# A change to a kernel

A Trainium2 kernel in Tile for eight cores. Each change is traced through the code before it is run; then its result is given, and at the end why.

## The inputs

From the reference program:

~~~python
kernel_name = 'mk_sandwich_d1_jaxref_r2_a9e720'
_drawn_inputs = setup_float32
def setup_float32(seed: int=0):
    np.random.seed(seed)
    _w = jnp.asarray
    def _L0_attn_setup():
        import jax, jax.numpy as jnp
        import numpy as np
        H = 16
        W = 128
        NEG = -1000000000.0
        key = jax.random.key(0)
        k1, k2 = jax.random.split(key)
        x = jax.random.normal(k1, (4, 2048, 512), dtype=jnp.float32)
        w_qkv = jax.random.normal(k2, (512, 1536), dtype=jnp.float32) * 0.02
        return {'x': x, 'w_qkv': w_qkv}
    _L0_attn_in = _L0_attn_setup()
    def _L0_ffn_setup():
        import jax, jax.numpy as jnp
        import numpy as np
        B, S, H, F, E = (8, 1024, 512, 2048, 8)
        INIT_LAMBDA = 0.2
        key = jax.random.key(0)
        ks = jax.random.split(key, 12)
        std = 0.02
        return {'hidden_states': jax.random.normal(ks[0], (B, S, H), jnp.float32), 'gate_w1': jax.random.normal(ks[1], (H, H), jnp.float32) * 0.01, 'gate_b1': jnp.zeros((H,), jnp.float32), 'gate_w2': jax.random.normal(ks[2], (E, H), jnp.float32) * 0.01, 'gate_b2': jnp.full((E,), INIT_LAMBDA, jnp.float32), 'W1': jax.random.normal(ks[3], (F, H), jnp.float32) * std, 'b1': jax.random.normal(ks[4], (F,), jnp.float32) * std, 'W2': jax.random.normal(ks[5], (H, F), jnp.float32) * std, 'b2': jax.random.normal(ks[6], (H,), jnp.float32) * std, 'TW1': jax.random.normal(ks[7], (E, F, H), jnp.float32) * std, 'Tb1': jax.random.normal(ks[8], (E, F), jnp.float32) * std, 'TW2': jax.random.normal(ks[9], (E, H, F), jnp.float32) * std, 'Tb2': jax.random.normal(ks[10], (E, H), jnp.float32) * std}
    _L0_ffn_in = _L0_ffn_setup()
    _d = {'L0_attn_x': _L0_attn_in['x'], 'L0_attn_w_qkv': _L0_attn_in['w_qkv'], 'L0_ffn_gate_w1': _L0_ffn_in['gate_w1'], 'L0_ffn_gate_b1': _L0_ffn_in['gate_b1'], 'L0_ffn_gate_w2': _L0_ffn_in['gate_w2'], 'L0_ffn_gate_b2': _L0_ffn_in['gate_b2'], 'L0_ffn_W1': _L0_ffn_in['W1'], 'L0_ffn_b1': _L0_ffn_in['b1'], 'L0_ffn_W2': _L0_ffn_in['W2'], 'L0_ffn_b2': _L0_ffn_in['b2'], 'L0_ffn_TW1': _L0_ffn_in['TW1'], 'L0_ffn_Tb1': _L0_ffn_in['Tb1'], 'L0_ffn_TW2': _L0_ffn_in['TW2'], 'L0_ffn_Tb2': _L0_ffn_in['Tb2']}
    _x0 = _d['L0_attn_x']
    _d['L0_attn_x'] = jax.random.normal(jax.random.fold_in(jax.random.key(0), 1), (4, 2048, 512), dtype=_x0.dtype)
    del _x0
    return _d
def setup_float32(seed=0):
    import zlib
    import numpy as np
    out = dict(_drawn_inputs(seed))
    spreads = {'L0_ffn_gate_b1': (0.0, 0.737), 'L0_ffn_gate_b2': (0.20000000298023224, 0.2)}
    factors = {'L0_ffn_gate_w1': 3.548, 'L0_ffn_Tb1': 4.153, 'L0_ffn_Tb2': 2.72}
    for name, (base, spread) in spreads.items():
        noise = np.random.default_rng([zlib.crc32(name.encode()), seed]).standard_normal(out[name].shape)
        drawn = base * np.exp(spread * noise) if base else spread * noise
        out[name] = jnp.asarray(drawn.astype(out[name].dtype))
    for name, factor in factors.items():
        out[name] = (out[name] * factor).astype(out[name].dtype)
    return out
def setup_inputs():
    return {k: jnp.asarray(v).astype(jnp.bfloat16) for k, v in setup_float32(0).items()}
~~~

## The kernel

This version passes the check below.

~~~python
from concourse import bass, mybir
from concourse.masks import make_identity
import concourse.tile as tile
BF = mybir.dt.bfloat16
F32 = mybir.dt.float32
ACT = mybir.ActivationFunctionType
ALU = mybir.AluOpType
AX = mybir.AxisListType
from concourse.libnrt import PhysicalAddress, get_dma_mask_from_physical, logical_to_physical_core_id
EPS = 1e-5
def phys_core(arm, rank):
    return logical_to_physical_core_id(arm.logical - arm.logical % 8 + rank, arm.node_id_4 & 1, trn_type="TRN2")
def input_shard_spec():
    c8 = ("core_a", "core_b", "hbm")
    return {
        "L0_attn_x": (("core_a", "core_b"), None, None),
        "L0_ffn_W1": (c8, None),
        "L0_ffn_W2": (None, c8),
        "L0_ffn_TW1": (None, c8, None),
        "L0_ffn_TW2": (None, None, c8),
    }
def kernel(tc, ins, outs):
    nc = tc.nc
    out = outs[0]
    x = ins["L0_attn_x"]
    P = 128
    SC = 32 ** -0.5
    ET = mybir.EngineType
    PE, AC, DV, PL = ET.PE, ET.Activation, ET.DVE, ET.Pool
    from contextlib import ExitStack
    with ExitStack() as es:
        pp = es.enter_context(tc.tile_pool(name="persist", bufs=1))
        big = es.enter_context(tc.tile_pool(name="big", bufs=2))
        sm = es.enter_context(tc.tile_pool(name="small", bufs=6))
        wk = es.enter_context(tc.tile_pool(name="work", bufs=2))
        W1r = pp.tile([P, 2, 8, 4, 128], BF, name="W1r")
        W2r = pp.tile([P, 2, 8, 512], BF, name="W2r")
        wq = W1r[:].rearrange("p a r k f -> p (a r k f)")[:, 0:6144].rearrange("p (k n) -> p k n", k=4)
        pst = ExitStack()
        psS = pst.enter_context(tc.tile_pool(name="psS", bufs=5, space=bass.MemoryType.PSUM))
        psM = pst.enter_context(tc.tile_pool(name="psM", bufs=3, space=bass.MemoryType.PSUM))
        pid = nc.sync.partition_id()
        half = pid % 2
        x1 = pp.tile([P, 9, 512], BF, name="x1")
        wv = ins["L0_attn_w_qkv"][:, :].rearrange("(k p) n -> p k n", p=P)
        for k in range(2):
            nc.scalar.dma_start(out=wq[:, k, 0:1024], in_=wv[:, k, 0:1024])
        for j in range(9):
            off = (half * (15 - 2 * j) + j) * 128
            nc.sync.dma_start(out=x1[:, j], in_=x[0, bass.ds(off, 128), :])
            if j == 2:
                for k in range(2, 4):
                    nc.sync.dma_start(out=wq[:, k, 0:1024], in_=wv[:, k, 0:1024])
            if j == 5:
                nc.sync.dma_start(out=wq[:, :, 1024:1536], in_=wv[:, :, 1024:1536])
        gw1T = pp.tile([P, 4, 512], BF, name="gw1T")
        nc.sync.dma_start_transpose(out=gw1T[:], in_=ins["L0_ffn_gate_w1"][:, :])
        w2n = pp.tile([8, 512], BF, name="w2n")
        nc.sync.dma_start(out=w2n[:], in_=ins["L0_ffn_gate_w2"][:, :])
        b2c = pp.tile([8, 1], BF, name="b2c")
        nc.sync.dma_start(out=b2c[:], in_=ins["L0_ffn_gate_b2"][:].rearrange("(p o) -> p o", o=1))
        bn = pp.tile([4, 128], BF, name="bn")
        nc.sync.dma_start(out=bn[:], in_=ins["L0_ffn_gate_b1"][:].rearrange("(a b) -> a b", b=128))
        tb1 = pp.tile([9, 2048], BF, name="tb1")
        nc.sync.dma_start(out=tb1[0:8], in_=ins["L0_ffn_Tb1"][:, :])
        nc.sync.dma_start(out=tb1[8:9], in_=ins["L0_ffn_b1"][:].rearrange("(a b) -> a b", a=1))
        tb2 = pp.tile([9, 512], BF, name="tb2")
        nc.sync.dma_start(out=tb2[0:8], in_=ins["L0_ffn_Tb2"][:, :])
        nc.sync.dma_start(out=tb2[8:9], in_=ins["L0_ffn_b2"][:].rearrange("(a b) -> a b", a=1))
        tw1 = big.tile([P, 16, 512], BF, tag="big", name="tw1")
        tw2 = big.tile([P, 32, 256], BF, tag="big", name="tw2")
        w1n = pp.tile([P, 2, 512], BF, name="w1n")
        w2m = pp.tile([P, 4, 256], BF, name="w2m")
        nc.sync.dma_start(out=w1n[:], in_=ins["L0_ffn_W1"][:, :].rearrange("(k p) n -> p k n", p=P))
        nc.sync.dma_start(out=w2m[:], in_=ins["L0_ffn_W2"][:, :].rearrange("(k p) n -> p k n", p=P))
        def LD(e):
            if e < 8:
                nc.sync.dma_start(out=tw1[16 * e:16 * e + 16], in_=ins["L0_ffn_TW1"][e].rearrange("(g f) h -> f g h", f=16))
            else:
                e -= 8
                nc.sync.dma_start(out=tw2[16 * e:16 * e + 16], in_=ins["L0_ffn_TW2"][e].rearrange("(g h) f -> h g f", h=16))
        ident = pp.tile([P, P], BF, name="ident")
        make_identity(nc, ident[:])
        nhalf = pp.tile([P, 1], F32, name="nhalf")
        nc.gpsimd.memset(nhalf[:], -0.5)
        onec = pp.tile([P, 1], F32, name="onec")
        nc.gpsimd.memset(onec[:], 1.0)
        gmask = pp.tile([P, 16], F32, name="gmask")
        ex8 = pp.tile([8, 8, 16], BF, name="ex8")
        w2rep = pp.tile([P, 4, P], BF, name="w2rep")
        gb1 = pp.tile([P, 4], F32, name="gb1")
        gb1n = pp.tile([P, 4], F32, name="gb1n")
        xh2T = pp.tile([P, 4, 1024], BF, name="xh2T")
        hp = pp.tile([P, 4, 5], F32, name="hp")
        hs = pp.tile([P, 4], BF, name="hs")
        hsf = pp.tile([P, 4], F32, name="hsf")
        hsall = pp.tile([P, 8, 4], BF, name="hsall")
        ri = pp.tile([P, 8, 16], F32, name="ri")
        idr = ident[:].unsqueeze(1).broadcast_to([P, 4, 128])
        def mm_tile(shape, dt):
            return psM.tile(shape, dt, tag="mm", name="mm")
        def prep_first(_):
            nc.vector.tensor_reduce(out=gmask[:], in_=ident[:].rearrange("p (e f) -> p f e", f=16), axis=AX.X, op=ALU.add)
            nc.vector.tensor_copy(out=ex8[:], in_=ident[0:8, 0:8].unsqueeze(2).broadcast_to([8, 8, 16]))
        def prep_misc():
            e8 = ex8[:].rearrange("p a b -> p (a b)")
            pw = mm_tile([P, 4, 128], F32)
            for ob in range(4):
                nc.tensor.matmul(pw[:, ob], w2n[:, ob * 128:(ob + 1) * 128], e8, start=True, stop=True)
            nc.vector.tensor_scalar_mul(out=w2rep[:], in0=pw[:], scalar1=1.0 / 2048)
            pb = mm_tile([P, 4], BF)
            nc.tensor.transpose(pb[:], bn[:], ident[0:4, 0:4])
            nc.vector.tensor_copy(out=gb1[:], in_=pb[:])
            nc.vector.tensor_scalar_mul(out=gb1n[:], in0=gb1[:], scalar1=-1.0)
            for o, cn in enumerate((384.0, 512.0, 0.0, 128.0)):
                nc.vector.tensor_scalar_mul(out=hp[:, o, 2:3], in0=gb1[:, o:o + 1], scalar1=cn)
        def ln_stats(src):
            st = sm.tile([P, 6], F32, tag="bnst", name="bnst")
            nc.vector.bn_stats(out=st[:], in_=src)
            return ln_rest(st[:])
        def ln_rest(st):
            ag = sm.tile([P, 2], F32, tag="bnag", name="bnag")
            nc.vector.bn_aggr(out=ag[:], in_=st)
            ve = sm.tile([P, 1], F32, tag="ve", name="ve")
            nc.vector.tensor_scalar_add(out=ve[:], in0=ag[:, 1:2], scalar1=EPS)
            rs = sm.tile([P, 1], F32, tag="rs", name="rs")
            nc.gpsimd.tensor_tensor(out=rs[:], in0=ve[:], in1=nhalf[:, 0:1], op=ALU.pow)
            return ag[:, 0:1], rs[:]
        def ln_apply(dst, src, m, rs, eng=nc.vector):
            eng.tensor_scalar(out=dst, in0=src, scalar1=m, scalar2=rs, op0=ALU.subtract, op1=ALU.mult)
        def WU(n):
            wt = mm_tile([P, 4, 128], F32)
            for _ in range(n):
                nc.tensor.matmul(wt[:], ident[:], idr, start=True, stop=True)
        with tc.tile_pool(name="attn", bufs=1) as pa, tc.manual_schedule(engines={PE, AC, DV, PL, ET.SP}):
            QT = pa.tile([P, 4, 1024], BF, name="QT")
            KT = pa.tile([P, 4, 1280], BF, name="KT")
            V = pa.tile([P, 10, 16, 33], BF, name="V")
            nc.gpsimd.memset(V[:, 1:10, :, 32:33], 1.0)
            xT = [pa.tile([P, 4, 384], BF, name=f"xT{c}") for c in range(3)]
            xh = {}
            blk = {}
            dmy = sm.tile([1, 8], F32, tag="dmy", name="dmy")
            st1 = {}
            def As(w):
                st1[w] = ln_stats(x1[:, w])
            def Ap(w):
                xh[w] = wk.tile([P, 512], BF, tag="xh", bufs=5, name="xh")
                ln_apply(xh[w][:], x1[:, w], *st1[w], eng=nc.gpsimd if w >= 6 else nc.vector)
            def T(w):
                c, i = divmod(w, 3)
                if c:
                    nc.sync.dma_start_transpose(out=xT[c][:, :, i * 128:(i + 1) * 128], in_=xh[w][:])
                    return
                pt = mm_tile([P, 4, 128], BF)
                for k in range(4):
                    nc.tensor.transpose(pt[:, k], xh[w][:, k * 128:(k + 1) * 128], ident[:])
                nc.scalar.copy(out=xT[c][:, :, i * 128:(i + 1) * 128], in_=pt[:])
            def QK(c, g, which):
                dst, col = ((QT, 0), (KT, 512))[which]
                n = 384 if (c < 2 or which) else 256
                ps = mm_tile([P, 512], F32)
                for k in range(4):
                    nc.tensor.matmul(ps[:, :n], wq[:, k, col + g * 128:col + (g + 1) * 128], xT[c][:, k, :n], start=(k == 0), stop=(k == 3))
                e = nc.scalar.copy if (c == 0 and which) else nc.vector.tensor_copy
                o = c * 384 + which * 128
                e(out=dst[:, g, o:o + n], in_=ps[:, :n])
            def VV(w):
                c, i = divmod(w, 3)
                ps = mm_tile([P, 512], F32)
                for k in range(4):
                    nc.tensor.matmul(ps[:], xT[c][:, k, i * 128:(i + 1) * 128], wq[:, k, 1024:1536], start=(k == 0), stop=(k == 3))
                (nc.scalar.copy if w < 3 else nc.vector.tensor_copy)(out=V[:, w + 1, :, 0:32], in_=ps[:].rearrange("p (h e) -> p h e", e=32))
            def s_tiles():
                t = [psS.tile([P, 512], F32, tag="sc", name="sc") for _ in range(4)]
                return t, [pa.tile([P, 1024], BF, tag="PT", bufs=22, name="PT") for _ in range(2)]
            def s_exp(ps, pt):
                for r, a in enumerate(ps):
                    nc.scalar.activation(out=pt[r // 2][:, (r % 2) * 512:(r % 2) * 512 + 512], in_=a[:], func=ACT.Exp, scale=SC)
            def D1(w, gp):
                q0 = max(w - 1, 0)
                ps, pt = s_tiles()
                for gg in range(2):
                    for r in range(4):
                        g, o = gp * 2 + gg, (r % 2) * 512 + gg * 256
                        nc.tensor.matmul(ps[r][:, gg * 256:gg * 256 + 256], KT[r * 32:r * 32 + 32, g, (w + 1) * 128:(w + 2) * 128], QT[r * 32:r * 32 + 32, g, q0 * 128:q0 * 128 + 256], start=True, stop=True)
                        for q in range(2):
                            blk[(w, q0 + q, g * 4 + r)] = pt[r // 2][:, o + q * 128:o + (q + 1) * 128]
                s_exp(ps, pt)
            def D2(w, n):
                ps, pt = s_tiles()
                for g in range(4):
                    for r in range(4):
                        o = (r % 2) * 512 + g * 128
                        nc.tensor.matmul(ps[r][:, g * 128:g * 128 + 128], KT[r * 32:r * 32 + 32, g, (w + 1) * 128:(w + 2) * 128], QT[r * 32:r * 32 + 32, g, n * 128:(n + 1) * 128], start=True, stop=True)
                        blk[(w, n, g * 4 + r)] = pt[r // 2][:, o:o + 128]
                s_exp(ps, pt)
            att = {}
            xh2 = {}
            def PV(n, hf):
                ks = [w for w in (n - 1, n, n + 1) if w >= 0]
                if hf == 0:
                    att[n] = wk.tile([P, 512], BF, tag="att", bufs=3, name="att")
                ps = mm_tile([P, 8, 33], F32)
                for hh in range(8):
                    h = hf * 8 + hh
                    for w in ks:
                        nc.tensor.matmul(ps[:, hh], blk[(w, n, h)], V[:, w + 1, h], start=(w == ks[0]), stop=(w == ks[-1]))
                norm(n, hf, ps)
            def norm(n, hf, ps):
                r = ri[:, n, hf * 8:hf * 8 + 8]
                nc.vector.reciprocal(out=r, in_=ps[:, :, 32])
                nc.vector.tensor_tensor(out=att[n][:, hf * 256:(hf + 1) * 256].rearrange("p (h e) -> p h e", e=32), in0=ps[:, :, 0:32], in1=r.unsqueeze(2).broadcast_to([P, 8, 32]), op=ALU.mult)
            st2 = {}
            def L1(n):
                st2[n] = ln_stats(att[n][:])
            half_st = {}
            def LH(n, hf):
                if hf == 0:
                    half_st[n] = sm.tile([P, 2, 6], F32, tag="bnst2", name="bnst2")
                nc.vector.bn_stats(out=half_st[n][:, hf], in_=att[n][:, hf * 256:(hf + 1) * 256])
                if hf == 1:
                    st2[n] = ln_rest(half_st[n][:])
            def L2(n):
                y = wk.tile([P, 512], BF, tag="y", name="y")
                ln_apply(y[:], att[n][:], *st2[n], eng=nc.gpsimd if n < 4 else nc.vector)
                (nc.gpsimd if n < 6 else nc.vector).tensor_tensor(out=x1[:, n], in0=x1[:, n], in1=y[:], op=ALU.add)
                if n >= 6:
                    st2[n] = ln_stats(x1[:, n])
            def LS(n):
                st2[n] = ln_stats(x1[:, n])
            def L3(n):
                xh2[n] = wk.tile([P, 512], BF, tag="xh2", bufs=4, name="xh2")
                ln_apply(xh2[n][:], x1[:, n], *st2[n])
            def T3(n):
                if n < 5:
                    nc.sync.dma_start_transpose(out=xh2T[:, :, n * 128:(n + 1) * 128], in_=xh2[n][:])
                    return
                if n == 7:
                    for e, k0 in ((nc.scalar.copy, 0), (nc.vector.tensor_copy, 2)):
                        pt = mm_tile([P, 2, 128], BF)
                        for k in range(2):
                            nc.tensor.transpose(pt[:, k], xh2[n][:, (k0 + k) * 128:(k0 + k + 1) * 128], ident[:])
                        e(out=xh2T[:, k0:k0 + 2, n * 128:(n + 1) * 128], in_=pt[:])
                    return
                pt = mm_tile([P, 4, 128], BF)
                for k in range(4):
                    nc.tensor.transpose(pt[:, k], xh2[n][:, k * 128:(k + 1) * 128], ident[:])
                nc.scalar.copy(out=xh2T[:, :, n * 128:(n + 1) * 128], in_=pt[:])
            cnt = pp.tile([P, 1], F32, name="cnt")
            okn = pp.tile([1, 1], mybir.dt.int32, name="okn")
            pfl = []
            def FL(k):
                if k == 0:
                    t1 = wk.tile([P, 128], F32, tag="fl", bufs=2, name="fl")
                    t2 = wk.tile([P, 128], F32, tag="fl", bufs=2, name="fl")
                    rr = ri[:].rearrange("p n h -> p (n h)")
                    nc.vector.tensor_scalar(out=t1[:], in0=rr, scalar1=1e-20, scalar2=None, op0=ALU.is_ge)
                    nc.vector.scalar_tensor_tensor(out=t2[:], in0=rr, scalar=1e20, in1=t1[:], op0=ALU.is_le, op1=ALU.mult, accum_out=cnt[:])
                elif k == 1:
                    pfl.append(mm_tile([1, 1], F32))
                    nc.tensor.matmul(pfl[0][:], cnt[:], onec[:], start=True, stop=True)
                else:
                    nc.vector.tensor_copy(out=okn[:], in_=pfl[0][:])
            def HS(_):
                nc.vector.tensor_reduce(out=hsf[:], in_=hp[:, :, 0:4], axis=AX.X, op=ALU.add)
            gcol = (0, 1, 3, 4)
            def G(c, o):
                t0, n = ((0, 384), (384, 256), (640, 256), (896, 128))[c]
                ps = mm_tile([P, 384], F32)
                for k in range(4):
                    nc.tensor.matmul(ps[:, :n], gw1T[:, k, o * 128:(o + 1) * 128], xh2T[:, k, t0:t0 + n], start=(k == 0), stop=(k == 3))
                gj = wk.tile([P, 384], BF, tag="gj", name="gj")
                if (c == 0 and o < 2) or (c == 3 and o % 2):
                    nc.vector.tensor_scalar(out=gj[:, :n], in0=ps[:, :n], scalar1=gb1n[:, o:o + 1], scalar2=0.0, op0=ALU.max, op1=ALU.add, accum_out=hp[:, o, gcol[c]:gcol[c] + 1])
                else:
                    nc.scalar.activation(out=gj[:, :n], in_=ps[:, :n], func=ACT.Relu, bias=gb1[:, o:o + 1], accum_out=hp[:, o, gcol[c]:gcol[c] + 1])
            def DG(w):
                nc.scalar.activation(out=dmy[:], in_=gb1[0:1, 0:1].broadcast_to([1, 8]), func=ACT.Gelu_apprx_tanh)
            env = dict(As=As, Ap=Ap, L1=L1, LH=LH, HS=HS, FL=FL, WU=WU, PMa=prep_first, L2=L2, L3=L3, LS=LS, DG=DG, T=T, QK=QK, VV=VV, D1=D1, D2=D2, PV=PV, T3=T3, G=G, LD=LD, PM=prep_misc)
            def run(text):
                for tok in text.split():
                    name, *a = tok.split(":")
                    if name == "QKb":
                        c, g = map(int, a)
                        QK(c, g, 0)
                        QK(c, g, 1)
                    else:
                        env[name](*map(int, a))
            def slow():
                for n in range(8):
                    off = (half * (15 - 2 * n) + n) * 128
                    nc.sync.dma_start(out=x1[:, n], in_=x[0, bass.ds(off, 128), :])
                nc.vector.tensor_copy(out=KT[:, :, 0:128], in_=KT[:, :, 128:256])
                nc.gpsimd.memset(V[:, 0], 0.0)
                nc.gpsimd.memset(hp[:, :, 0:4], 0.0)
                hq = pp.tile([P, 4], F32, name="hq")
                at = pp.tile([P, 512], BF, name="at")
                xo = pp.tile([P, 512], BF, name="xo")
                qg = pp.tile([P, 128], BF, name="qg")
                kg = pp.tile([P, 384], BF, name="kg")
                with tc.For_i(0, 8) as n:
                    with tc.For_i(0, 4) as g:
                        po = mm_tile([P, 4, 33], F32)
                        nc.vector.tensor_copy(out=qg[:], in_=QT[:, bass.ds(g, 1), bass.ds(n * 128, 128)].rearrange("p a t -> p (a t)"))
                        nc.vector.tensor_copy(out=kg[:], in_=KT[:, bass.ds(g, 1), bass.ds(n * 128, 384)].rearrange("p a t -> p (a t)"))
                        for r in range(4):
                            ps = psS.tile([P, 384], F32, tag="sc", name="ssc")
                            nc.tensor.matmul(ps[:], qg[r * 32:r * 32 + 32], kg[r * 32:r * 32 + 32], start=True, stop=True)
                            mx = sm.tile([P, 1], F32, tag="mx", name="mx")
                            nc.vector.tensor_reduce(out=mx[:], in_=ps[:], axis=AX.X, op=ALU.max)
                            nm = sm.tile([P, 1], F32, tag="nm", name="nm")
                            nc.vector.tensor_scalar_mul(out=nm[:], in0=mx[:], scalar1=-SC)
                            e = pa.tile([P, 1024], BF, tag="PT", bufs=22, name="e")
                            nc.scalar.activation(out=e[:, 0:384], in_=ps[:], func=ACT.Exp, scale=SC, bias=nm[:])
                            pt = mm_tile([P, 3, 128], BF)
                            for i in range(3):
                                nc.tensor.transpose(pt[:, i], e[:, i * 128:(i + 1) * 128], ident[:])
                            eT = pa.tile([P, 1024], BF, tag="PT", bufs=22, name="eT")
                            nc.vector.tensor_copy(out=eT[:, 0:384], in_=pt[:].rearrange("p a b -> p (a b)"))
                            for i in range(3):
                                nc.tensor.matmul(po[:, r], eT[:, i * 128:(i + 1) * 128], V[:, bass.ds(n + i, 1), bass.ds(g * 4 + r, 1)], start=(i == 0), stop=(i == 2))
                        rc = sm.tile([P, 4], F32, tag="rc", name="rc")
                        nc.vector.reciprocal(out=rc[:], in_=po[:, :, 32])
                        nc.vector.tensor_tensor(out=at[:, bass.ds(g * 128, 128)].rearrange("p (h e) -> p h e", e=32), in0=po[:, :, 0:32], in1=rc[:].unsqueeze(2).broadcast_to([P, 4, 32]), op=ALU.mult)
                    xn = x1[:, bass.ds(n, 1)].rearrange("p a f -> p (a f)")
                    m, rs = ln_stats(at[:])
                    ln_apply(xo[:], at[:], m, rs)
                    nc.vector.tensor_tensor(out=xn, in0=xn, in1=xo[:], op=ALU.add)
                    m, rs = ln_stats(xn)
                    ln_apply(xo[:], xn, m, rs)
                    pt = mm_tile([P, 4, 128], BF)
                    for k in range(4):
                        nc.tensor.transpose(pt[:, k], xo[:, k * 128:(k + 1) * 128], ident[:])
                    nc.vector.tensor_copy(out=xh2T[:, :, bass.ds(n * 128, 128)], in_=pt[:])
                with tc.For_i(0, 7) as n:
                    for o in range(4):
                        ps = mm_tile([P, 128], F32)
                        for k in range(4):
                            nc.tensor.matmul(ps[:], gw1T[:, k, o * 128:(o + 1) * 128], xh2T[:, k, bass.ds(n * 128, 128)], start=(k == 0), stop=(k == 3))
                        gj = wk.tile([P, 384], BF, tag="gj", name="gj")
                        nc.scalar.activation(out=gj[:, 0:128], in_=ps[:], func=ACT.Relu, bias=gb1[:, o:o + 1], accum_out=hq[:, o:o + 1])
                    nc.vector.tensor_tensor(out=hp[:, :, 0], in0=hp[:, :, 0], in1=hq[:], op=ALU.add)
                for o in (1, 3):
                    nc.vector.tensor_scalar_mul(out=hp[:, o, 2:3], in0=gb1[:, o:o + 1], scalar1=128.0)
            run("""
            PMa:0 As:0 As:1 Ap:0 WU:17 T:0 WU:3 As:2 Ap:1 T:1 WU:3 Ap:2 T:2 WU:4 QKb:0:0 QKb:0:1 As:3
            D1:0:0 As:4 QKb:0:2 Ap:3 QKb:0:3 T:3
            D1:0:1 Ap:4 As:5 VV:0 T:4
            D1:1:0 VV:1 Ap:5 T:5 As:6 Ap:6
            D1:1:1 VV:2 QK:1:0:0 As:7 Ap:7 QK:1:1:0
            D2:1:2 QK:1:2:0 QK:1:3:0 PV:0:0 As:8 Ap:8
            D1:2:0 PV:0:1 QK:1:0:1 L1:0 T:6 T:7 T:8
            D1:2:1 QK:1:1:1 L2:0 QK:1:2:1 PM LD:0 LD:1
            D2:2:3 PV:1:0 PV:1:1 QK:1:3:1 LS:0 LD:2 LD:3
            D1:3:0 L1:1 VV:3
            D1:3:1 L3:0 L2:1 VV:4 T3:0 LD:4 LD:5
            D2:3:4 PV:2:0 PV:2:1 LS:1 LD:6
            D1:4:0 L1:2 QK:2:0:0 L3:1 VV:5
            D1:4:1 L2:2 QK:2:1:0 QK:2:2:0 T3:1 LD:7 LD:8
            D2:4:5 PV:3:0 PV:3:1 LS:2 QK:2:3:0
            D1:5:0 L1:3 QK:2:0:1 L3:2 QK:2:1:1 T3:2 LD:9 LD:10
            D1:5:1 L2:3 QK:2:2:1 VV:6
            D2:5:6 PV:4:0 PV:4:1 LS:3
            D1:6:0 L1:4 QK:2:3:1 VV:7 L3:3 T3:3 LD:11 LD:12
            D1:6:1 L2:4 VV:8 G:0:0
            D1:7:0 LS:4 PV:5:0 PV:5:1
            D1:7:1 L1:5 PV:6:0 L3:4 T3:4 LD:13 LD:14 LD:15 G:0:1
            D2:6:7 L2:5 PV:6:1 L1:6
            D2:8:7 LS:5 L2:6 G:0:2 G:0:3 PV:7:0 LH:7:0 PV:7:1 LH:7:1 L3:5 L3:6 G:1:0 G:1:1 G:1:2 T3:5 T3:6 G:1:3 L2:7 FL:0 G:2:0 G:2:1 G:2:2
            FL:1 L3:7 FL:2 T3:7 G:2:3
            """)
            okv = nc.values_load(okn[:], min_val=0, max_val=16384)
            with tc.If(okv < 16384, preferred_fallthrough_block=False):
                slow()
            HS(0)
            for o in range(4):
                G(3, o)
            nc.vector.tensor_tensor(out=hs[:], in0=hsf[:], in1=hp[:, :, 4], op=ALU.add)
            DG(0)
        pst.close()
        with tc.tile_pool(name="ffn", bufs=1) as pf, tc.tile_pool(name="psF", bufs=8, space=bass.MemoryType.PSUM, reuse_waits="tile") as psF:
            stage = pf.tile([P, 8, 8, 512], BF, name="stage")
            def f_tile(shape, dt=F32):
                return psF.tile(shape, dt, tag="f", name="f")
            def s_buf(i):
                return stage[:, 4 + i].rearrange("p (b t) (k f) -> p b t k f", t=2, k=4)
            with tc.collective(replica_groups=[list(range(8))], shared_outs=[hsall[:], W1r[:], W2r[:]], sems=5) as cc:
                s = cc.sems
                inc = cc.remote_dma_broadcast_einops(hsall[:], hs[:], remote_sem=s[0], repeat="R p f -> S p R f")
                cc.wait_inc(s[0], inc, acquire=[hsall[:]])
                def m_tile(wt, fb, u, warm=0):
                    hbs = [(u * 2 + i, f_tile([P, 4, 128])) for i in range(2)]
                    for hb, ps in hbs:
                        lhs = w1n[:, fb, hb * 128:(hb + 1) * 128] if wt == 0 else w2m[:, hb, fb * 128:(fb + 1) * 128]
                        for _ in range(warm):
                            nc.tensor.matmul(ps[:], lhs, idr, start=True, stop=True)
                        warm = 0
                        nc.tensor.matmul(ps[:], lhs, idr, start=True, stop=False)
                    return hbs
                def m_add(wt, fb, hbs, S):
                    for hb, ps in hbs:
                        for q in range(8):
                            lhs = tw1[:, fb * 8 + q, hb * 128:(hb + 1) * 128] if wt == 0 else tw2[:, hb * 8 + q, fb * 128:(fb + 1) * 128]
                            nc.tensor.matmul(ps[:, :, q * 16:(q + 1) * 16], lhs, G[:], start=False, stop=(q == 7))
                        (nc.vector.tensor_copy if hb == 1 else nc.scalar.copy)(out=S[:, :, 0, hb], in_=ps[:])
                        nc.vector.tensor_copy(out=S[:, :, 1, hb], in_=S[:, :, 0, hb])
                def m_send(wt, fb, S):
                    dst = (W1r[:, fb].rearrange("p r k f -> p r (k f)"), W2r[:, fb])[wt]
                    sem = s[1 + wt * 2 + fb]
                    inc = cc.remote_dma_broadcast_einops(dst, S.rearrange("p b t k f -> p (b t) (k f)"), remote_sem=sem, rearrange="R P S F -> S P R F")
                    cc.wait_inc(sem, inc, acquire=[dst])
                with tc.manual_schedule(engines={PE, AC, DV}):
                    pg = f_tile([P, 4])
                    t00 = [m_tile(0, 0, u) for u in range(2)]
                    t01 = [m_tile(0, 1, 0, warm=0)]
                    nc.tensor.matmul(pg[:], ex8[:].rearrange("p a b -> p (a b)"), b2c[:].broadcast_to([8, 4]), start=True, stop=False)
                    hv = hsall[:].rearrange("p (b t) o -> p t o b", t=2)
                    for t in range(2):
                        for ob in range(4):
                            nc.tensor.matmul(pg[:], w2rep[:, ob], hv[:, t, ob], start=False, stop=(t == 1 and ob == 3))
                    G = pp.tile([P, 4, 16], BF, name="G")
                    nc.vector.tensor_tensor(out=G[:], in0=gmask[:].unsqueeze(1).broadcast_to([P, 4, 16]), in1=pg[:].unsqueeze(2).broadcast_to([P, 4, 16]), op=ALU.mult)
                    go = pp.tile([9, P], BF, name="go")
                    nc.gpsimd.memset(go[:], 1.0)
                    vb = nc.vector.partition_id() // 2
                    S00 = s_buf(0)
                    for hbs in t00:
                        m_add(0, 0, hbs, S00)
                    m_send(0, 0, S00)
                    pg8 = f_tile([8, 4])
                    nc.tensor.matmul(pg8[:], ident[0:8, 0:8], b2c[:].broadcast_to([8, 4]), start=True, stop=False)
                    for t in range(2):
                        for ob in range(4):
                            nc.tensor.matmul(pg8[:], w2rep[:, ob].rearrange("p (e f) -> p f e", f=16)[:, 0], hv[:, t, ob], start=False, stop=(t == 1 and ob == 3))
                    g8 = pp.tile([8, 4], F32, name="g8")
                    nc.vector.tensor_copy(out=g8[:], in_=pg8[:])
                    nc.vector.tensor_copy(out=go[0:8, :], in_=g8[:, bass.ds(vb, 1)].broadcast_to([8, P]))
                    t01.append(m_tile(0, 1, 1))
                    S01 = s_buf(1)
                    for hbs in t01:
                        m_add(0, 1, hbs, S01)
                    m_send(0, 1, S01)
                    pmb = f_tile([P, 16])
                    for fb in range(16):
                        nc.tensor.matmul(pmb[:, fb:fb + 1], tb1[:, fb * 128:(fb + 1) * 128], go[:, 0:1], start=True, stop=True)
                    mb1 = pp.tile([P, 16], F32, name="mb1")
                    nc.vector.tensor_copy(out=mb1[:], in_=pmb[:])
                    t10 = [m_tile(1, 0, u) for u in range(2)]
                    S10 = s_buf(2)
                    for hbs in t10:
                        m_add(1, 0, hbs, S10)
                    m_send(1, 0, S10)
                    pb2 = f_tile([P, 512])
                    nc.tensor.matmul(pb2[:], go[:], tb2[:], start=True, stop=True)
                    mb2 = pp.tile([P, 512], BF, name="mb2")
                    t11 = [m_tile(1, 1, u) for u in range(2)]
                    S11 = s_buf(3)
                    for hbs in t11:
                        m_add(1, 1, hbs, S11)
                    m_send(1, 1, S11)
                    nc.vector.tensor_copy(out=mb2[:], in_=pb2[:])
            with tc.collective(replica_groups=[list(range(8))], shared_outs=[stage[:]], sems=8) as cc, tc.manual_schedule(engines={PE}):
                s = cc.sems
                uT = [big.tile([P, 16, 512], BF, tag="big", name="uT") for _ in range(2)]
                for fb in range(2):
                    for c in range(2):
                        for R in range(8):
                            ps = f_tile([P, 512])
                            for k in range(4):
                                nc.tensor.matmul(ps[:], W1r[:, fb, R, k], xh2T[:, k, c * 512:(c + 1) * 512], start=(k == 0), stop=(k == 3))
                            nc.scalar.activation(out=uT[c][:, fb * 8 + R], in_=ps[:], func=ACT.Gelu_apprx_tanh, bias=mb1[:, R * 2 + fb:R * 2 + fb + 1])
                for j in range(8):
                    c, t = divmod(j, 4)
                    lhs = [(uT[c][:, fb * 8 + R, t * 128:(t + 1) * 128], fb, R) for fb in range(2) for R in range(8)]
                    y = wk.tile([P, 512], BF, tag="y", name="y")
                    if j < 7:
                        ps = f_tile([P, 512])
                        for i, (l, fb, R) in enumerate(lhs):
                            nc.tensor.matmul(ps[:], l, W2r[:, fb, R], start=(i == 0), stop=(i == 15))
                        z = wk.tile([P, 512], F32, tag="z", name="z")
                        nc.vector.tensor_tensor(out=z[:], in0=ps[:], in1=mb2[:], op=ALU.add)
                        m, rs = ln_stats(z[:])
                        ln_apply(y[:], z[:], m, rs)
                    else:
                        st = sm.tile([P, 2, 6], F32, tag="bnst2", name="bnst2")
                        zz = []
                        for hf in range(2):
                            cs = slice(hf * 256, hf * 256 + 256)
                            ps = f_tile([P, 256])
                            nc.tensor.matmul(ps[:], go[:], tb2[:, cs], start=True, stop=False)
                            for i, (l, fb, R) in enumerate(lhs):
                                nc.tensor.matmul(ps[:], l, W2r[:, fb, R, cs], start=False, stop=(i == 15))
                            nc.vector.bn_stats(out=st[:, hf], in_=ps[:])
                            zz.append((cs, ps))
                        m, rs = ln_rest(st[:])
                        for cs, ps in zz:
                            ln_apply(y[:, cs], ps[:], m, rs)
                    ot = stage[:, j, 0]
                    nc.vector.tensor_tensor(out=ot, in0=x1[:, j], in1=y[:], op=ALU.add)
                    for arm in tc.SwitchCoreId([mybir.EngineType.Pool, mybir.EngineType.SP], n=256):
                        rank = arm.logical % 8
                        src = phys_core(arm, rank)
                        dst = phys_core(arm, 0)
                        pa = PhysicalAddress.from_phys(dst)
                        if rank:
                            cc.remote_dma(stage[:, j, rank], ot, remote_sem=s[j], pid=pa.pnc, routing_id=pa.rid, dma_engine_mask=get_dma_mask_from_physical(src, dst))
                        else:
                            if j == 0:
                                cc.wait_entry_barrier(synchronizes=[])
                            n = sum(bin(get_dma_mask_from_physical(phys_core(arm, r), dst)).count("1") for r in range(1, 8))
                            cc.wait_inc(s[j], n, acquire=[stage[:, j]])
                            for t2 in range(2):
                                jj = 15 - j if t2 else j
                                nc.sync.dma_start(out=out[:, jj * 128:(jj + 1) * 128, :].rearrange("b p f -> p b f"), in_=stage[:, j].rearrange("p (b t) f -> p t b f", t=2)[:, t2])
~~~

## The check

Each version is built for the chip and then run in the instruction-level simulator with its race detector on. The run must end, and the outputs must be finite and agree with the reference within bounds. A version can fail by a data race, a semaphore race, a deadlock, NaN or inf, wrong values, a read of memory that it has not written, or a refusal by the build. The simulator fills memory that was never written with NaN and refuses most reads of bytes that still belong to an earlier tile. Tile gives a tile its slot at its first write; tiles of one tag take their slots in the order in which the code first writes them, while other ready work may be reordered; a deadlock over slots is found when the kernel is built.

## Change 1, to the kernel above

~~~diff
--- before.py
+++ after.py
@@ -92,9 +92,11 @@
         gb1n = pp.tile([P, 4], F32, name="gb1n")
         xh2T = pp.tile([P, 4, 1024], BF, name="xh2T")
         hp = pp.tile([P, 4, 5], F32, name="hp")
-        hs = pp.tile([P, 4], BF, name="hs")
+        hs = pp.tile([P, 2, 4], BF, name="hs")
         hsf = pp.tile([P, 4], F32, name="hsf")
-        hsall = pp.tile([P, 8, 4], BF, name="hsall")
+        st7 = pp.tile([P, 2], F32, name="st7")
+        rs7 = pp.tile([P, 1], F32, name="rs7")
+        hsall = pp.tile([P, 8, 8], BF, name="hsall")
         ri = pp.tile([P, 8, 16], F32, name="ri")
         idr = ident[:].unsqueeze(1).broadcast_to([P, 4, 128])
         def mm_tile(shape, dt):
@@ -113,17 +115,17 @@
             nc.vector.tensor_copy(out=gb1[:], in_=pb[:])
             nc.vector.tensor_scalar_mul(out=gb1n[:], in0=gb1[:], scalar1=-1.0)
             for o, cn in enumerate((384.0, 512.0, 0.0, 128.0)):
-                nc.vector.tensor_scalar_mul(out=hp[:, o, 2:3], in0=gb1[:, o:o + 1], scalar1=cn)
-        def ln_stats(src):
+                nc.vector.tensor_scalar_mul(out=hp[:, o, 4:5], in0=gb1[:, o:o + 1], scalar1=cn)
+        def ln_stats(src, *to):
             st = sm.tile([P, 6], F32, tag="bnst", name="bnst")
             nc.vector.bn_stats(out=st[:], in_=src)
-            return ln_rest(st[:])
-        def ln_rest(st):
-            ag = sm.tile([P, 2], F32, tag="bnag", name="bnag")
+            return ln_rest(st[:], *to)
+        def ln_rest(st, ag=None, rs=None):
+            ag = ag or sm.tile([P, 2], F32, tag="bnag", name="bnag")
             nc.vector.bn_aggr(out=ag[:], in_=st)
             ve = sm.tile([P, 1], F32, tag="ve", name="ve")
             nc.vector.tensor_scalar_add(out=ve[:], in0=ag[:, 1:2], scalar1=EPS)
-            rs = sm.tile([P, 1], F32, tag="rs", name="rs")
+            rs = rs or sm.tile([P, 1], F32, tag="rs", name="rs")
             nc.gpsimd.tensor_tensor(out=rs[:], in0=ve[:], in1=nhalf[:, 0:1], op=ALU.pow)
             return ag[:, 0:1], rs[:]
         def ln_apply(dst, src, m, rs, eng=nc.vector):
@@ -225,10 +227,8 @@
                 y = wk.tile([P, 512], BF, tag="y", name="y")
                 ln_apply(y[:], att[n][:], *st2[n], eng=nc.gpsimd if n < 4 else nc.vector)
                 (nc.gpsimd if n < 6 else nc.vector).tensor_tensor(out=x1[:, n], in0=x1[:, n], in1=y[:], op=ALU.add)
-                if n >= 6:
-                    st2[n] = ln_stats(x1[:, n])
             def LS(n):
-                st2[n] = ln_stats(x1[:, n])
+                st2[n] = ln_stats(x1[:, n], *((st7, rs7) if n == 7 else ()))
             def L3(n):
                 xh2[n] = wk.tile([P, 512], BF, tag="xh2", bufs=4, name="xh2")
                 ln_apply(xh2[n][:], x1[:, n], *st2[n])
@@ -263,18 +263,20 @@
                 else:
                     nc.vector.tensor_copy(out=okn[:], in_=pfl[0][:])
             def HS(_):
-                nc.vector.tensor_reduce(out=hsf[:], in_=hp[:, :, 0:4], axis=AX.X, op=ALU.add)
-            gcol = (0, 1, 3, 4)
+                nc.vector.tensor_reduce(out=hsf[:], in_=hp[:, :, 0:5], axis=AX.X, op=ALU.add)
+                nc.vector.tensor_copy(out=hs[:, 0], in_=hsf[:])
             def G(c, o):
-                t0, n = ((0, 384), (384, 256), (640, 256), (896, 128))[c]
+                t0, n = ((0, 384), (384, 256), (640, 128), (768, 128), (896, 128))[c]
                 ps = mm_tile([P, 384], F32)
                 for k in range(4):
                     nc.tensor.matmul(ps[:, :n], gw1T[:, k, o * 128:(o + 1) * 128], xh2T[:, k, t0:t0 + n], start=(k == 0), stop=(k == 3))
                 gj = wk.tile([P, 384], BF, tag="gj", name="gj")
-                if (c == 0 and o < 2) or (c == 3 and o % 2):
-                    nc.vector.tensor_scalar(out=gj[:, :n], in0=ps[:, :n], scalar1=gb1n[:, o:o + 1], scalar2=0.0, op0=ALU.max, op1=ALU.add, accum_out=hp[:, o, gcol[c]:gcol[c] + 1])
-                else:
-                    nc.scalar.activation(out=gj[:, :n], in_=ps[:, :n], func=ACT.Relu, bias=gb1[:, o:o + 1], accum_out=hp[:, o, gcol[c]:gcol[c] + 1])
+                acc = hp[:, o, c:c + 1] if c < 4 else hs[:, 1, o:o + 1]
+                with nc.allow_low_precision(reason="hs is sent in bf16"):
+                    if (c == 0 and o < 2) or (c == 4 and o % 2):
+                        nc.vector.tensor_scalar(out=gj[:, :n], in0=ps[:, :n], scalar1=gb1n[:, o:o + 1], scalar2=0.0, op0=ALU.max, op1=ALU.add, accum_out=acc)
+                    else:
+                        nc.scalar.activation(out=gj[:, :n], in_=ps[:, :n], func=ACT.Relu, bias=gb1[:, o:o + 1], accum_out=acc)
             def DG(w):
                 nc.scalar.activation(out=dmy[:], in_=gb1[0:1, 0:1].broadcast_to([1, 8]), func=ACT.Gelu_apprx_tanh)
             env = dict(As=As, Ap=Ap, L1=L1, LH=LH, HS=HS, FL=FL, WU=WU, PMa=prep_first, L2=L2, L3=L3, LS=LS, DG=DG, T=T, QK=QK, VV=VV, D1=D1, D2=D2, PV=PV, T3=T3, G=G, LD=LD, PM=prep_misc)
@@ -293,7 +295,7 @@
                     nc.sync.dma_start(out=x1[:, n], in_=x[0, bass.ds(off, 128), :])
                 nc.vector.tensor_copy(out=KT[:, :, 0:128], in_=KT[:, :, 128:256])
                 nc.gpsimd.memset(V[:, 0], 0.0)
-                nc.gpsimd.memset(hp[:, :, 0:4], 0.0)
+                nc.gpsimd.memset(hp[:, :, 0:5], 0.0)
                 hq = pp.tile([P, 4], F32, name="hq")
                 at = pp.tile([P, 512], BF, name="at")
                 xo = pp.tile([P, 512], BF, name="xo")
@@ -327,13 +329,13 @@
                     m, rs = ln_stats(at[:])
                     ln_apply(xo[:], at[:], m, rs)
                     nc.vector.tensor_tensor(out=xn, in0=xn, in1=xo[:], op=ALU.add)
-                    m, rs = ln_stats(xn)
+                    m, rs = ln_stats(xn, st7, rs7)
                     ln_apply(xo[:], xn, m, rs)
                     pt = mm_tile([P, 4, 128], BF)
                     for k in range(4):
                         nc.tensor.transpose(pt[:, k], xo[:, k * 128:(k + 1) * 128], ident[:])
                     nc.vector.tensor_copy(out=xh2T[:, :, bass.ds(n * 128, 128)], in_=pt[:])
-                with tc.For_i(0, 7) as n:
+                with tc.For_i(0, 6) as n:
                     for o in range(4):
                         ps = mm_tile([P, 128], F32)
                         for k in range(4):
@@ -341,8 +343,8 @@
                         gj = wk.tile([P, 384], BF, tag="gj", name="gj")
                         nc.scalar.activation(out=gj[:, 0:128], in_=ps[:], func=ACT.Relu, bias=gb1[:, o:o + 1], accum_out=hq[:, o:o + 1])
                     nc.vector.tensor_tensor(out=hp[:, :, 0], in0=hp[:, :, 0], in1=hq[:], op=ALU.add)
-                for o in (1, 3):
-                    nc.vector.tensor_scalar_mul(out=hp[:, o, 2:3], in0=gb1[:, o:o + 1], scalar1=128.0)
+                for o in range(4):
+                    nc.vector.tensor_scalar_mul(out=hp[:, o, 4:5], in0=gb1[:, o:o + 1], scalar1=128.0 * (o % 2))
             run("""
             PMa:0 As:0 As:1 Ap:0 WU:17 T:0 WU:3 As:2 Ap:1 T:1 WU:3 Ap:2 T:2 WU:4 QKb:0:0 QKb:0:1 As:3
             D1:0:0 As:4 QKb:0:2 Ap:3 QKb:0:3 T:3
@@ -367,16 +369,14 @@
             D1:7:0 LS:4 PV:5:0 PV:5:1
             D1:7:1 L1:5 PV:6:0 L3:4 T3:4 LD:13 LD:14 LD:15 G:0:1
             D2:6:7 L2:5 PV:6:1 L1:6
-            D2:8:7 LS:5 L2:6 G:0:2 G:0:3 PV:7:0 LH:7:0 PV:7:1 LH:7:1 L3:5 L3:6 G:1:0 G:1:1 G:1:2 T3:5 T3:6 G:1:3 L2:7 FL:0 G:2:0 G:2:1 G:2:2
-            FL:1 L3:7 FL:2 T3:7 G:2:3
+            D2:8:7 LS:5 L2:6 G:0:2 G:0:3 PV:7:0 LH:7:0 PV:7:1 LH:7:1 G:1:0 G:1:1 FL:0 L3:5 LS:6 G:1:2 FL:1 G:1:3 L2:7 FL:2 T3:5 L3:6 LS:7 G:2:0 T3:6 G:2:1 G:2:2 G:2:3
             """)
             okv = nc.values_load(okn[:], min_val=0, max_val=16384)
             with tc.If(okv < 16384, preferred_fallthrough_block=False):
                 slow()
-            HS(0)
-            for o in range(4):
-                G(3, o)
-            nc.vector.tensor_tensor(out=hs[:], in0=hsf[:], in1=hp[:, :, 4], op=ALU.add)
+            run("""
+            L3:7 G:3:0 G:3:1 T3:7 G:3:2 G:3:3 HS:0 G:4:0 G:4:1 G:4:2 G:4:3
+            """)
             DG(0)
         pst.close()
         with tc.tile_pool(name="ffn", bufs=1) as pf, tc.tile_pool(name="psF", bufs=8, space=bass.MemoryType.PSUM, reuse_waits="tile") as psF:
@@ -387,7 +387,7 @@
                 return stage[:, 4 + i].rearrange("p (b t) (k f) -> p b t k f", t=2, k=4)
             with tc.collective(replica_groups=[list(range(8))], shared_outs=[hsall[:], W1r[:], W2r[:]], sems=5) as cc:
                 s = cc.sems
-                inc = cc.remote_dma_broadcast_einops(hsall[:], hs[:], remote_sem=s[0], repeat="R p f -> S p R f")
+                inc = cc.remote_dma_broadcast_einops(hsall[:], hs[:].rearrange("p s o -> p (s o)"), remote_sem=s[0], repeat="R p f -> S p R f")
                 cc.wait_inc(s[0], inc, acquire=[hsall[:]])
                 def m_tile(wt, fb, u, warm=0):
                     hbs = [(u * 2 + i, f_tile([P, 4, 128])) for i in range(2)]
@@ -416,11 +416,13 @@
                     t01 = [m_tile(0, 1, 0, warm=0)]
                     nc.tensor.matmul(pg[:], ex8[:].rearrange("p a b -> p (a b)"), b2c[:].broadcast_to([8, 4]), start=True, stop=False)
                     hv = hsall[:].rearrange("p (b t) o -> p t o b", t=2)
-                    for t in range(2):
-                        for ob in range(4):
-                            nc.tensor.matmul(pg[:], w2rep[:, ob], hv[:, t, ob], start=False, stop=(t == 1 and ob == 3))
+                    for ob in range(4):
+                        for i in range(4):
+                            nc.tensor.matmul(pg[:], w2rep[:, ob], hv[:, i // 2, (i % 2) * 4 + ob], start=False, stop=(ob == 3 and i == 3))
                     G = pp.tile([P, 4, 16], BF, name="G")
                     nc.vector.tensor_tensor(out=G[:], in0=gmask[:].unsqueeze(1).broadcast_to([P, 4, 16]), in1=pg[:].unsqueeze(2).broadcast_to([P, 4, 16]), op=ALU.mult)
+                    gb = pp.tile([P, 4], BF, name="gb")
+                    nc.vector.tensor_copy(out=gb[:], in_=pg[:])
                     go = pp.tile([9, P], BF, name="go")
                     nc.gpsimd.memset(go[:], 1.0)
                     vb = nc.vector.partition_id() // 2
@@ -429,10 +431,7 @@
                         m_add(0, 0, hbs, S00)
                     m_send(0, 0, S00)
                     pg8 = f_tile([8, 4])
-                    nc.tensor.matmul(pg8[:], ident[0:8, 0:8], b2c[:].broadcast_to([8, 4]), start=True, stop=False)
-                    for t in range(2):
-                        for ob in range(4):
-                            nc.tensor.matmul(pg8[:], w2rep[:, ob].rearrange("p (e f) -> p f e", f=16)[:, 0], hv[:, t, ob], start=False, stop=(t == 1 and ob == 3))
+                    nc.tensor.matmul(pg8[:], ident[:].rearrange("p (e f) -> p f e", f=16)[:, 0], gb[:], start=True, stop=True)
                     g8 = pp.tile([8, 4], F32, name="g8")
                     nc.vector.tensor_copy(out=g8[:], in_=pg8[:])
                     nc.vector.tensor_copy(out=go[0:8, :], in_=g8[:, bass.ds(vb, 1)].broadcast_to([8, P]))
~~~

### Trace

1. The hunks, in order.
   - Tiles: `hs` becomes [P,2,4] and `hsall` [P,8,8]; `st7`, `rs7` are new in `pp`.
   - `prep_misc`: the bias constant moves from `hp` column 2 to column 4.
   - `ln_stats`/`ln_rest`: optional destinations for mean/variance and rstd.
   - `L2` loses its stats for n>=6; `LS(7)` writes `st7`, `rs7`.
   - `HS` reduces five columns and writes `hs[:, 0]`. `G` has five chunks, with chunk 4 accumulating into bf16 `hs[:, 1]`.
   - `slow`: memset width, stats destination, loop bound 6, constants.
   - Token text: the tail is reordered; tile 7 work moves behind the `tc.If`.
   - Broadcast of eight values per rank; 16 gate matmuls into `pg`; new `gb`; `pg8` becomes one matmul.

2. Space. Per-partition bytes, padded to 32.
   - `pp` before: W1r+W2r 32768, x1 9216, gw1T 4096, w2n 1024, b2c 32, bn 256, tb1 4096, tb2 1024, w1n 2048, w2m 2048, ident 256, nhalf+onec 64, gmask 64, ex8 256, w2rep 1024, gb1+gb1n 64, xh2T 8192, hp 96, hs+hsf 64, hsall 64, ri 512, cnt+okn 64, the `slow` tiles 3104, G/go/g8/mb1/mb2 1504. Sum: 71936.
   - Growth: st7 32, rs7 32, hsall 64, gb 32, giving 72096.
   - `big` 32768, `sm` 1920, `wk` 20992, `attn` 8192+10240+10560+9216+45056 = 83264.
   - Total 211040. The Trainium skill's SBUF page leaves about 208 KiB, so about 1800 remain. It fits.

3. Do the constants still match the chunks? The vector path sums max(x,-b), so it lacks n*b per chunk. It serves c=0 for o<2 (384) and c=4 for odd o (128). Per o that is 384, 384+128=512, 0, 128, exactly `(384.0, 512.0, 0.0, 128.0)`. Column 4 is written only by `prep_misc` and `slow`; chunks 0 to 3 write columns 0 to 3. `hp[:, :, 0:5]` is therefore wholly written before `HS`. The constant for chunk 4 rides in half 0 while its sum rides in half 1; both halves are added on the PE.

4. Do the chunks cover the tokens? 0-384, 384-640, 640-768, 768-896, 896-1024: tiles 0-2, 3-4, 5, 6, 7. G:1 follows T3:4, G:2 follows T3:5, G:3 follows T3:6, and G:4 follows T3:7. No chunk reads an unwritten column of `xh2T`.

5. Is an LN statistic missing after `L2` lost its block? The text has `L2:6 ... LS:6 ... L3:6` and `L2:7 ... LS:7`, then `L3:7` behind the branch. `L2:7` itself uses `st2[7]` from `LH:7:1`, before `LS:7` replaces it. `L3:5` has `LS:5` ahead of it. Each reader has its writer.

6. The optional destinations. `ln_stats(x1[:, 7], st7, rs7)` reaches `ln_rest(st[:], st7, rs7)`; `bn_aggr` fills both columns of `st7`, and gpsimd writes `rs7` from SBUF `ve` and `nhalf`. All are legal on those engines. The other calls, but for the one in `slow` that also passes `st7, rs7`, pass nothing and take pool tiles. `ag or sm.tile(...)` relies on a tile object being truthy, the ordinary case for a Python object; no printed line contradicts it.

7. The branch. Does the slow path leave the tail consistent? It rewrites `x1`, `xh2T` and, at n=7 last, `st7`/`rs7`, so `L3:7` normalises tile 7 with the right statistics. Its G loop now runs n=0..5 into column 0, tiles 0-5; columns 1, 2 and 3 are zeroed and G:3 then fills column 3 with tile 6. Column 4 becomes 128 for odd o and 0 otherwise, matching c=4. On the fast path `st7` comes from `LS:7`. Because both are persistent, the read after the `If` names one address on both paths.

8. PSUM slots and engine order in the tail. Tag `mm` has three slots. First writes: G:1:0, G:1:1, G:1:2, FL:1, G:1:3, T3:5, G:2:0. G:2:0 needs a free slot; that of FL:1 is released by `FL:2` on the vector queue. `FL:2` sits behind L3:5, LS:6 and L2:7, none of which needs G:2:0. FL:1 waits on `cnt` from `FL:0`, earlier on the vector queue. Behind the branch: G:3:0, G:3:1, two T3:7 tiles, G:3:2, with evacuations on ACT and DVE in the same order. `xh2` for tile 7 reuses tile 3's slot, long read. No cycle appears.

9. Is bf16 `accum_out` legal? `hs[:, 1, o:o + 1]` is [P,1] in SBUF, written by ACT for even o and DVE for odd o, at distinct 2-byte addresses; element alignment suffices by the SBUF page. Both instructions sit inside `allow_low_precision`, which answers the builder's precision check. One bf16 rounding of a 128-token sum is comparable to the old rounding of the full sum. `HS` writes bytes 0-7, chunk 4 bytes 8-15: all of `hs` is written before the send.

10. The broadcast. `hs` viewed "p (s o)" is [P,8], matching f=8 in `hsall` [P,8,8]. `hv` is [P,2,8,4]. For ob=0: i=0 gives t=0, index 0; i=1 t=0, index 4; i=2 t=1, index 0; i=3 t=1, index 4. For ob=3, i=3: t=1, index 7. All 16 slices are read once, and `w2rep[:, ob]` fits both halves. `start` is only on the b2c matmul and `stop` only on the final one. The semaphore and its `inc` come from the same call as before.

11. The single `pg8` matmul. `ident` viewed "p (e f) -> p f e" with index 0 is [P,8] holding columns 16e, so out[e,b] = `gb[16e, b]`. `ex8` and `w2rep` repeat expert e over rows 16e..16e+15, so that row is gate e with its bias. `gb` is cast from `pg` by the vector after the closing matmul and before `pg8` on the PE. `go` was bf16 already, so the precision is unchanged. Banks: pg 1, t00 4, t01 2, pg8 the eighth; the next `m_tile` takes banks freed by earlier copies. The `gb` reader stands ahead of the S00 copies on the vector queue, so `pg` is freed without a cycle.

12. Forecast. No step found a fault. The riskiest new access is the bf16 accumulator into `hs[:, 1]`, closed by the `allow_low_precision` block and the disjoint bytes; next is the read of `st7` past the branch, closed by its persistence. The remaining doubts are the builder's treatment of that accumulator and the narrow space margin. The version should pass.

Verdict before the run: it passes the check (chance of passing: 83 in 100).

### Result

The version passed the check.

## Why change 1 passed

A near version read memory that it had not written, or went out of bounds:

~~~text
concourse.bass_interp.WorkerFailure: Worker process crashed during simulation: 1 (exit code 1), 2 (exit code 1), 3 (exit code 1), 4 (exit code 1), 5 (exit code 1), 6 (exit code 1), 7 (exit code 1), 8 (exit code 1)
Worker 1 raised RuntimeError: Attempt to read data for sbuf tensor hp_166 (id: 28) accessed memory that's partially uninitialized
(The other workers' errors are in this exception's `raised`, and on stderr.)
~~~

From that version to this one:

~~~diff
--- before.py
+++ after.py
@@ -92,5 +92,5 @@
         gb1n = pp.tile([P, 4], F32, name="gb1n")
         xh2T = pp.tile([P, 4, 1024], BF, name="xh2T")
-        hp = pp.tile([P, 4, 6], F32, name="hp")
+        hp = pp.tile([P, 4, 5], F32, name="hp")
         hs = pp.tile([P, 2, 4], BF, name="hs")
         hsf = pp.tile([P, 4], F32, name="hsf")
@@ -116,5 +116,5 @@
             nc.vector.tensor_scalar_mul(out=gb1n[:], in0=gb1[:], scalar1=-1.0)
             for o, cn in enumerate((384.0, 512.0, 0.0, 128.0)):
-                nc.vector.tensor_scalar_mul(out=hp[:, o, 5:6], in0=gb1[:, o:o + 1], scalar1=cn)
+                nc.vector.tensor_scalar_mul(out=hp[:, o, 4:5], in0=gb1[:, o:o + 1], scalar1=cn)
         def ln_stats(src, *to):
             st = sm.tile([P, 6], F32, tag="bnst", name="bnst")
@@ -264,5 +264,5 @@
                     nc.vector.tensor_copy(out=okn[:], in_=pfl[0][:])
             def HS(_):
-                nc.vector.tensor_reduce(out=hsf[:], in_=hp[:, :, 0:6], axis=AX.X, op=ALU.add)
+                nc.vector.tensor_reduce(out=hsf[:], in_=hp[:, :, 0:5], axis=AX.X, op=ALU.add)
                 nc.vector.tensor_copy(out=hs[:, 0], in_=hsf[:])
             def G(c, o):
@@ -345,5 +345,5 @@
                     nc.vector.tensor_tensor(out=hp[:, :, 0], in0=hp[:, :, 0], in1=hq[:], op=ALU.add)
                 for o in range(4):
-                    nc.vector.tensor_scalar_mul(out=hp[:, o, 5:6], in0=gb1[:, o:o + 1], scalar1=128.0 * (o % 2))
+                    nc.vector.tensor_scalar_mul(out=hp[:, o, 4:5], in0=gb1[:, o:o + 1], scalar1=128.0 * (o % 2))
             run("""
             PMa:0 As:0 As:1 Ap:0 WU:17 T:0 WU:3 As:2 Ap:1 T:1 WU:3 Ap:2 T:2 WU:4 QKb:0:0 QKb:0:1 As:3
~~~

The easiest break is the set of `hp` columns that `HS` adds. `G` sends chunks 0 to 3 to `hp[:, o, c:c + 1]`, and chunk 4 to `hs[:, 1, o:o + 1]`, so no chunk ever writes an `hp` column 4. Here the bias constant of `prep_misc` fills that place, in `hp[:, o, 4:5]` for all four `o`. `HS` reads `hp[:, :, 0:5]`: four chunk columns and the constant, 20 words per partition, each with a writer on the straight path.

The near version had `hp` as [P, 4, 6], put the constant in `hp[:, o, 5:6]` and reduced `hp[:, :, 0:6]`. Column 4 then had no writer outside `slow`, whose memset of `hp[:, :, 0:5]` would have covered it only if that branch ran. The message names `hp_166` as "partially uninitialized", and the only line outside `slow` that reads `hp` is the `tensor_reduce` in `HS`: 4 of its 24 words per partition were unwritten.

The deciding rule, that a read like this `tensor_reduce` may cover only written bytes, is in the stated check and in the message; the columns follow from the code. `hs` is also whole when sent: `HS` fills half 0 and chunk 4 fills half 1.

On a chip. No chip run of this version is shown, and a pass in the simulator leaves that open.

The trace in hindsight. The forecast was right. Step 3 decided it: `hp[:, :, 0:5]` is "wholly written before `HS`", which is what the near version lacked. Step 7 is false in "Column 4 becomes 128 for odd o": that line stores `gb1[:, o:o + 1]` times 128.0, so the value is 128 times the bias. Its conclusion about matching chunk 4 stands. The space sum of step 2, 211040 bytes, recounts the same. Step 6 rested on a guess that a tile object is truthy. The pass does not settle that: with a falsy tile `ln_rest` would take pool tiles, and `L3:7` would read the same values from them on the fast path. The pass does settle the builder's acceptance of the bf16 accumulator and that the narrow space margin is enough.

To carry over. When one accumulator column moves to another tile, list the writer of each column that the reducing read spans, on the path without the fallback branch, since a memset inside that branch can hide a gap.
